# A change to a kernel

A Trainium2 kernel in Tile for eight cores. Each change is traced through the code before it is run; then its result is given, and at the end why.

## The inputs

From the reference program:

~~~python
kernel_name = 'mk_macaron_d2_jaxref_r4_27bbb6'
~~~

The reference program's inputs, by name, type and shape, before any split over the cores:

~~~text
L0_attn_x: bfloat16 [4, 1024, 256]
L0_attn_W: bfloat16 [32, 256]
L0_attn_b: bfloat16 [32]
L0_ffn_w_gate: bfloat16 [704, 256]
L0_ffn_w_up: bfloat16 [704, 256]
L0_ffn_w_down: bfloat16 [256, 704]
L1_attn_w_attn: bfloat16 [768, 256]
L1_attn_b_attn: bfloat16 [768]
L1_attn_w_proj: bfloat16 [256, 256]
L1_attn_b_proj: bfloat16 [256]
L1_ffn_gate_w: bfloat16 [256, 8]
L1_ffn_gate_b: bfloat16 [8]
L1_ffn_sw1: bfloat16 [1, 256, 512]
L1_ffn_sb1: bfloat16 [1, 512]
L1_ffn_sw2: bfloat16 [1, 256, 256]
L1_ffn_sb2: bfloat16 [1, 256]
L1_ffn_rw1: bfloat16 [8, 256, 512]
L1_ffn_rb1: bfloat16 [8, 512]
L1_ffn_rw2: bfloat16 [8, 256, 256]
L1_ffn_rb2: bfloat16 [8, 256]
~~~

## The kernel

This version passes the check below. Parts that the changes do not touch are left out, as marked.

~~~python
from contextlib import ExitStack
import numpy as np
import concourse.bass as bass
from concourse import mybir
from concourse.libnrt import (
    TRN2_NUM_CORES_PER_NODE,
    PhysicalAddress,
    get_dma_mask_from_physical,
    logical_to_physical_core_id,
)
BF = mybir.dt.bfloat16
F16 = mybir.dt.float16
F32 = mybir.dt.float32
I32 = mybir.dt.int32
AF = mybir.ActivationFunctionType
ALU = mybir.AluOpType
AX = mybir.AxisListType
NODE = TRN2_NUM_CORES_PER_NODE
GROUP = [list(range(8))]
BN = 44
WSC = 256.0
XSC = 16.0
HSC = 4.0
def input_shard_spec():
    return {
        "L0_attn_x": (("core_a", "core_b"), None, None),
        "L0_ffn_w_down": (("core_a", "core_b", "hbm"), None),
    }
def _arms():
    same = all(
        logical_to_physical_core_id(i, 0, trn_type="TRN2")
        == logical_to_physical_core_id(i, 1, trn_type="TRN2")
        for i in range(NODE)
    )
    return NODE if same else 4 * NODE
def _route(arm, rank):
    base = arm.logical - arm.logical % 8
    dst = logical_to_physical_core_id(base + rank, arm.node_id_4, trn_type="TRN2")
    pa = PhysicalAddress.from_phys(dst)
    mask = get_dma_mask_from_physical(int(arm) % NODE, dst)
    return pa, mask
def kernel(tc, ins, outs):
    nc = tc.nc
    with ExitStack() as st:
        _Kernel(tc, nc, ins, outs[0], st).run()
class _Kernel:
    def __init__(self, tc, nc, ins, out, st):
        self.rot = 0
        self.tc, self.nc, self.ins, self.out = tc, nc, ins, out
        self.keep = st.enter_context(tc.tile_pool(name="keep", bufs=1))
        self.st = st
        self.dram = st.enter_context(tc.tile_pool(name="dr", bufs=1, space=bass.MemoryType.DRAM))
    def weave(self, tasks):
        done, live = set(), [list(t) for t in tasks]
        while live:
            for t in list(live):
                if not set(t[2]) <= done:
                    continue
# ... lines 59 to 63 left out
                except StopIteration:
                    live.remove(t)
                    done.add(t[0])
    def big(self, name="big"):
        return self.psum.tile([128, 2, 512], F32, name=name, tag="big", bufs=2)
    def cv(self, name="cv"):
        return self.psum.tile([128, 2, 512], F32, name=name, tag="cv", bufs=1)
    def any3(self, name):
        self.rot = (self.rot + 1) % 3
        return self.cv(name) if self.rot == 2 else self.big(name)
    def sm(self, shape=(128, 512), dt=F32, name="sm"):
        return self.psum.tile(list(shape), dt, name=name, tag="sm", bufs=self.nsm)
    def w(self, shape, dt, tag, bufs=2):
        return self.work.tile(list(shape), dt, name=tag, tag=tag, bufs=bufs)
    def k(self, shape, dt, name):
        return self.keep.tile(list(shape), dt, name=name)
    def phase(self, name):
        s = ExitStack()
        self.nsm = 4 if name == "a" else 2
        self.psum = s.enter_context(self.tc.tile_pool(
            name="ps" + name, bufs=2, space=bass.MemoryType.PSUM, reuse_waits="tile"))
        self.kp = s.enter_context(self.tc.tile_pool(name="kp" + name, bufs=1, reuse_waits="tile"))
        self.work = s.enter_context(self.tc.tile_pool(name="wk" + name, bufs=2, reuse_waits="tile"))
        return s
    def kk(self, shape, dt, name):
        return self.kp.tile(list(shape), dt, name=name)
    def load(self):
        nc, ins = self.nc, self.ins
        warm = self.k([1, 8], F32, "warm")
        nc.vector.memset(warm[:], 0.0)
        nc.scalar.activation(warm[:], warm[:], AF.Silu)
        pid = nc.sync.partition_id()
        par = pid % 2
        x = ins["L0_attn_x"]
        self.xin = self.kk([128, 4, 256], BF, "xin")
        wg = ins["L0_ffn_w_gate"][:, :].rearrange("(b j) k -> j b k", j=16)
        wu = ins["L0_ffn_w_up"][:, :].rearrange("(b j) k -> j b k", j=16)
        self.wgu_raw = self.kk([88, 2, 256], BF, "wgu_raw")
        for m, src in enumerate((wg, wu)):
            for i in range(2):
                nc.sync.dma_start(
                    out=self.wgu_raw[i * 44:(i + 1) * 44, m, :],
                    in_=src[bass.ds(pid * 2 + i, 1), :, :].rearrange("o b k -> (o b) k"),
                )
        self.wd_raw = self.kk([128, 176], BF, "wd_raw")
        for a in range(4):
            nc.scalar.dma_start(
                out=self.wd_raw[a * 32:(a + 1) * 32, :],
                in_=ins["L0_ffn_w_down"][:, a * 176:(a + 1) * 176],
            )
        nc.sync.dma_start(
            out=self.xin[:, 0:2, :], in_=x[0, bass.ds(par * 256, 256), :].rearrange("(t p) c -> p t c", p=128)
        )
        nc.sync.dma_start(
            out=self.xin[:, 2:4, :], in_=x[0, bass.ds(768 - par * 256, 256), :].rearrange("(t p) c -> p t c", p=128)
        )
        ident = np.eye(128, dtype=np.float32)
        kk = np.arange(128)[:, None]
        qq = np.arange(128)[None, :]
        mask = ((kk <= qq) & ~((qq % 2 == 1) & (kk == qq - 1))).astype(np.float32)
        flags = np.zeros((2, 128, 4), np.float32)
        for p in range(2):
            flags[p, :, 0] = p
            flags[p, :, 1] = 1 - p
        sel = np.zeros((128, 1024), np.float32)
        for e in range(8):
            sel[e, e * 128:(e + 1) * 128] = 1
        bones = np.zeros((128, 4), np.float32)
        for h in range(4):
            bones[h * 32:h * 32 + 16, h] = 1
        tab = nc.inline_tensor(np.concatenate([ident, mask, bones], 1), name="tab_const")
        ftab = nc.inline_tensor(flags, name="flag_const")
        stab = nc.inline_tensor(sel[:8], name="sel_const")
        tabs = self.kk([128, 260], F32, "tabs")
        nc.scalar.dma_start(out=tabs[:], in_=tab[:, :])
        self.flags = self.k([128, 4], F32, "flags")
        nc.sync.dma_start(
            out=self.flags[:], in_=ftab[bass.ds(par, 1), :, :].rearrange("o p c -> (o p) c")
        )
        self.par, self.npar = self.flags[:, 0:1], self.flags[:, 1:2]
        self.idf = tabs[:, 0:128]
        self.id16 = self.k([128, 128], F16, "id16")
        self.idb = self.k([128, 128], BF, "idb")
        self.mask = self.k([128, 128], BF, "mask")
        self.bones = self.k([128, 4], F16, "bones")
        nc.vector.tensor_copy(self.id16[:], tabs[:, 0:128])
        nc.gpsimd.tensor_copy(self.idb[:], tabs[:, 0:128])
        nc.gpsimd.tensor_copy(self.mask[:], tabs[:, 128:256])
        nc.gpsimd.tensor_copy(self.bones[:], tabs[:, 256:260])
        self.ones = self.k([1, 512], BF, "ones")
        nc.vector.memset(self.ones[:], 1.0)
        self.zrow = self.k([1, 128], BF, "zrow")
        nc.vector.memset(self.zrow[:], 0.0)
        self.nhalf = self.k([128, 8], F32, "nhalf")
        nc.vector.memset(self.nhalf[:], -0.5)
        self.sel = self.k([8, 8, 128], F16, "sel")
        nc.gpsimd.dma_start(out=self.sel[:].rearrange("p a b -> p (a b)"), in_=stab[:, :])
        self.cw_raw = self.kk([32, 256], BF, "cw_raw")
        nc.scalar.dma_start(out=self.cw_raw[:], in_=ins["L0_attn_W"][:, :])
        self.cb = self.k([1, 32], BF, "cb")
        nc.scalar.dma_start(out=self.cb[:], in_=ins["L0_attn_b"][:].unsqueeze(0))
        self.gw = self.k([128, 2, 8], BF, "gw")
# ... lines 166 to 176 left out
        ba = ins["L1_attn_b_attn"]
        nc.sync.dma_start(
            out=self.bpad[:, :, :, 0:16],
            in_=ba[0:512].rearrange("(o g h d) -> o g h d", o=1, g=8, h=4),
        )
        self.bv = self.k([128, 2], BF, "bv")
        nc.sync.dma_start(out=self.bv[:], in_=ba[512:768].rearrange("(c p) -> p c", p=128))
        self.bp = self.k([1, 256], BF, "bp")
        nc.sync.dma_start(out=self.bp[:], in_=ins["L1_attn_b_proj"][:].unsqueeze(0))
        zero = self.kk([128, 324], F16, "zero")
        nc.vector.memset(zero[:], 0.0)
        self.band = []
        for t in range(2):
            b = self.dram.tile([2, 20736], F16, name=f"band{t}")
            nc.scalar.dma_start(out=b[:].rearrange("a (p n) -> (a p) n", n=324), in_=zero[:])
            self.band.append(b)
        self.res = self.k([128, 4, 256], F32, "res")
    def load_late(self):
        nc, ins = self.nc, self.ins
        gate = self.wdn[0:1, 0, 0:1]
        self.w1 = self.k([128, 9, 2, 512], BF, "w1")
# ... lines 198 to 210 left out
        nc.sync.dma_start(out=self.wp_raw[:], in_=ins["L1_attn_w_proj"][:, :].rearrange("(n p) c -> p n c", p=128))
    def ln_stats(self, srcs):
        nc = self.nc
        n = len(srcs)
        mv = self.w([128, n, 2], F32, f"lnmv{n}", 3)
        for i, s in enumerate(srcs):
            st = self.w([128, 6], F32, "lnst", 4)
            nc.vector.bn_stats(st[:], s)
            nc.vector.bn_aggr(mv[:, i], st[:])
        ve = self.w([128, n], F32, f"lnve{n}", 3)
        rs = self.w([128, n], F32, f"lnrs{n}", 3)
        nb = self.w([128, n], F32, f"lnnb{n}", 3)
        nc.gpsimd.tensor_scalar(ve[:], mv[:, :, 1], 1e-5, None, ALU.add)
        nc.gpsimd.tensor_tensor(rs[:], ve[:], self.nhalf[:, 0:n], ALU.pow)
        nc.vector.scalar_tensor_tensor(nb[:], mv[:, :, 0], -1.0, rs[:], ALU.mult, ALU.mult)
        return [(rs[:, i:i + 1], nb[:, i:i + 1]) for i in range(n)]
    def apply(self, dst, src, sb):
        self.nc.scalar.activation(dst, src, AF.Identity, scale=sb[0], bias=sb[1])
    def exp01(self, dst, src, shape):
        nc = self.nc
        t = self.w(shape, F32, f"ex_t{shape[1]}")
        d = self.w(shape, F32, f"ex_d{shape[1]}")
        nc.scalar.activation(t[:], src, AF.Tanh, scale=0.5)
        nc.vector.tensor_scalar(d[:], t[:], -1.0, 1.0, ALU.mult, ALU.add)
        nc.vector.reciprocal(d[:], d[:])
        nc.vector.scalar_tensor_tensor(dst, t[:], 1.0, d[:], ALU.add, ALU.mult)
    def quant(self, src, p, nb, out, tag, floor=1e-12, sc=1.0, nudge=False, veng=None, oeng=None, nt=1):
        nc = self.nc
        veng, oeng = veng or nc.vector, oeng or nc.vector
        def bc(a):
            return a.unsqueeze(1).to_broadcast([p, 16, nb])
# ... lines 242 to 252 left out
        def qt(dt, tg, bufs=2):
            if n <= 256:
                t = self.w([128, 256], dt, tg + "s", bufs)[:, 0:n]
            else:
                t = self.w([128, 704], dt, tg, bufs)[:, 0:n]
            return t.rearrange("p (a b) -> p a b", b=nb)
# ... lines 259 to 271 left out
        def split(a):
            return a if nt == 1 else a.rearrange("p j (t b) -> p j t b", t=nt)
# ... lines 274 to 283 left out
        pt = self.sm((128, 2, 2, 128), F16, "wt")
# ... lines 285 to 298 left out
    def ffn_weights_down(self):
# ... lines 300 to 313 left out
        pt = self.sm((128, 6, 32), F16, "wt")
# ... lines 315 to 321 left out
        with tc.collective(replica_groups=GROUP, shared_outs=[self.wdn[:]], sems=1) as cc:
# ... lines 323 to 326 left out
            cc.wait_inc(cc.sems[0], 16, acquire=[self.wdn[:]])
    def ffn_in(self, src, res):
        nc = self.nc
        (sb,) = self.ln_stats([src])
# ... lines 331 to 335 left out
        pt = self.sm((128, 2, 128), F16, "fxt")
# ... lines 337 to 342 left out
        res.append(xt)
    def ffn_out(self, res, src, dst):
        nc = self.nc
        xt = res[0]
# ... lines 347 to 369 left out
        pt = self.sm((128, 6, 128), F16, "fht")
# ... lines 371 to 385 left out
        nc.vector.scalar_tensor_tensor(dst, po[:], 0.5 / (WSC * HSC), src, ALU.mult, ALU.add)
    def ffn(self, src, dst):
        res = []
        yield from self.ffn_in(src, res)
        yield
        yield from self.ffn_out(res, src, dst)
    def conv_setup(self):
        nc = self.nc
        pt = self.sm((128, 2, 32), BF, "cwt")
        for kc in range(2):
            nc.tensor.transpose(pt[:, kc, :], self.cw_raw[:, kc * 128:(kc + 1) * 128], self.idb[0:32, 0:32])
        self.cwT = self.k([128, 2, 32], BF, "cwT")
        nc.vector.tensor_copy(self.cwT[:], pt[:])
        self.cxn = self.kk([128, 4, 256], F16, "cxn")
        self.halo = self.kk([32, 2, 256], F16, "halo")
    def conv_ln(self, t):
        (sb,) = self.ln_stats([self.res[:, t, :]])
        self.apply(self.cxn[:, t, :], self.res[:, t, :], sb)
        yield
# ... lines 405 to 423 left out
    def conv(self, half):
        nc = self.nc
        xn = self.cxn
        ts = (2 * half, 2 * half + 1)
        pt = self.sm((128, 2, 2, 128), F16, "cxt")
# ... lines 429 to 431 left out
        xT = self.w([128, 2, 2, 128], F16, "cxT")
        nc.scalar.copy(xT[:], pt[:])
        yield
        pl = self.sm((128, 2, 32), F32, "cpl")[:]
# ... lines 436 to 439 left out
        mx = self.w([128, 2], F32, "cmx")
        nc.vector.tensor_reduce(mx[:], pl, op=ALU.max, axis=AX.X)
        lg = self.w([128, 2, 32], F32, "clg")
        nc.vector.tensor_tensor(lg[:], pl, mx[:].unsqueeze(2).to_broadcast([128, 2, 32]), ALU.subtract)
        ex = self.w([128, 2, 32], F32, "cex")
        self.exp01(ex[:].rearrange("p t k -> p (t k)"), lg[:].rearrange("p t k -> p (t k)"), [128, 64])
        yield
        sm = self.w([128, 2], F32, "csm")
        nc.vector.tensor_reduce(sm[:], ex[:], op=ALU.add, axis=AX.X)
        rc = self.w([128, 2], F32, "crc")
        nc.vector.reciprocal(rc[:], sm[:])
        wt = self.w([128, 2, 32], F16, "cw")
        nc.vector.tensor_tensor(wt[:], ex[:], rc[:].unsqueeze(2).to_broadcast([128, 2, 32]), ALU.mult)
        b = self.band[half]
        nc.sync.dma_start(out=b[:, 0:128 * 161].rearrange("t (l c) -> l t c", c=161)[:, :, 0:32], in_=wt[:])
        yield
        bd = self.w([128, 2, 160], F16, "cband")
        nc.sync.dma_start(out=bd[:], in_=b[:, 0:128 * 160].rearrange("t (l c) -> l t c", c=160))
        yield
        yield
        pt = self.sm((128, 2, 2, 128), F16, "cbt")
        bT = self.w([128, 2, 2, 128], F16, "cbT")
        for i in range(2):
            nc.tensor.transpose(pt[:, i, 0, :], bd[:, i, 0:128], self.id16[:])
            nc.tensor.transpose(pt[0:32, i, 1, :], bd[:, i, 128:160], self.id16[:])
        nc.scalar.copy(bT[:, :, 0, :], pt[:, :, 0, :])
        nc.vector.tensor_copy(bT[0:32, :, 1, :], pt[0:32, :, 1, :])
        yield
        for i, t in enumerate(ts):
            po = self.sm((128, 256), F32, "cpo")
            nxt = self.halo[:, half, :] if i else xn[0:32, t + 1, :]
            nc.tensor.matmul(po[:], bT[:, i, 0, :], xn[:, t, :], start=True, stop=False)
            nc.tensor.matmul(po[:], bT[0:32, i, 1, :], nxt, start=False, stop=True)
            nc.vector.tensor_tensor(self.res[:, t, :], po[:], self.res[:, t, :], ALU.add)
    def moe_setup(self):
        nc = self.nc
        pt = self.sm((128, 36), BF, "b1t")
        nc.tensor.transpose(pt[:], self.b1_raw[:], self.idb[0:36, 0:36])
        self.b1 = self.k([128, 36], F32, "b1")
        nc.vector.tensor_copy(self.b1[:], pt[:])
    def route(self, ts, xT, cwT):
        nc = self.nc
        n = len(ts)
        sb = self.ln_stats([self.res[:, t, :] for t in ts])
        c1 = self.cv("mt")
        pl = c1[:, 1, 0:n * 8].rearrange("p (t e) -> p t e", t=n)
        for i, t in enumerate(ts):
            xf = self.w([128, 256], F32, "mxf")
            self.apply(xf[:], self.res[:, t, :], sb[i])
            xh = self.w([128, 2, 256], F16, "mxh")
            nc.vector.tensor_copy(xh[:, 0, :], xf[:])
            nc.vector.tensor_tensor(xh[:, 1, :], xf[:], xh[:, 0, :], ALU.subtract)
            pt = self.big("mtt")[:].bitcast(F16)[:, 0, 0:512].rearrange("p (i c t) -> p i c t", i=2, c=2)
            for k in range(2):
                for kc in range(2):
                    nc.tensor.transpose(pt[:, k, kc, :], xh[:, k, kc * 128:(kc + 1) * 128], self.id16[:])
            xl = self.w([128, 2, 128], F16, "mxl")
            nc.scalar.copy(xT[:, :, i * 128:(i + 1) * 128], pt[:, 0])
            nc.vector.tensor_copy(xl[:], pt[:, 1])
            for kc in range(2):
                nc.tensor.matmul(pl[:, i], xT[:, kc, i * 128:(i + 1) * 128], self.gw[:, kc, :], start=kc == 0, stop=False)
                nc.tensor.matmul(pl[:, i], xl[:, kc, :], self.gw[:, kc, :], start=False, stop=False)
            nc.tensor.matmul(pl[:, i], self.ones[:, 0:128], self.gb[:], start=False, stop=True)
        lg = self.w([128, 4, 8], F32, "mlg")[:, 0:n]
        nc.vector.tensor_copy(lg, pl)
        top = self.w([128, 4, 8], F32, "mtop")[:, 0:n]
        for i in range(n):
            nc.vector.max(top[:, i], lg[:, i])
        ls = self.w([128, 4, 8], F32, "mls")[:, 0:n]
        nc.vector.tensor_tensor(ls, lg, top[:, :, 0:1].to_broadcast([128, n, 8]), ALU.subtract)
        ex = self.w([128, 4, 8], F32, "mex")[:, 0:n]
        self.exp01(ex.rearrange("p t e -> p (t e)"), ls.rearrange("p t e -> p (t e)"), [128, n * 8])
        sm = self.w([128, 4], F32, "msm")[:, 0:n]
        nc.vector.tensor_reduce(sm, ex, op=ALU.add, axis=AX.X)
        rc = self.w([128, 4], F32, "mrc")[:, 0:n]
        nc.vector.reciprocal(rc, sm)
        cwm = self.w([128, 4, 8], F32, "mcwm")[:, 0:n]
        nc.vector.tensor_tensor(cwm, lg, top[:, :, 1:2].to_broadcast([128, n, 8]), ALU.is_ge)
        nc.vector.tensor_tensor(ex, ex, rc.unsqueeze(2).to_broadcast([128, n, 8]), ALU.mult)
        cw = self.w([128, 4, 8], F16, "mcw")[:, 0:n]
        nc.vector.tensor_tensor(cw, cwm, ex, ALU.mult)
        pc = c1[:].bitcast(F16)[0:8, 0, 0:n * 128]
        for i in range(n):
            nc.tensor.transpose(pc[:, i * 128:(i + 1) * 128], cw[:, i], self.id16[:])
        nc.vector.tensor_copy(cwT[0:8], pc)
    def moe(self, ts, final, dst):
        nc = self.nc
        n = len(ts)
        N = n * 128
        xT = self.w([128, 2, 512], F16, "mxT", 2)[:, :, 0:N]
        cwT = self.w([9, 512], F16, "mcwT", 2)[:, 0:N]
        nc.gpsimd.memset(cwT, 1.0)
        self.route(ts, xT, cwT)
        na = (n + 1) // 2
        acc = [self.sm((128, 2, 256), F32, "macc") for _ in range(na)]
        for a in acc:
            nc.tensor.matmul(
                a[:].rearrange("p a b -> p (a b)"), self.zrow[:], self.ones[:], start=True, stop=False
            )
        for e in (8, 0, 1, 2, 3, 4, 5, 6, 7):
            h = self.w([128, 2, 512], F16, "mh", 3)
            hs = h if e == 8 else self.w([128, 2, 512], F16, "mhs", 3)
            for j in range(2):
                ps = self.any3("mab")
                for m in range(2):
                    f0 = m * 256 + j * 128
                    for kc in range(2):
                        nc.tensor.matmul(
                            ps[:, m, 0:N], self.w1[:, e, kc, f0:f0 + 128], xT[:, kc, :], start=kc == 0, stop=kc == 1
                        )
                sa = self.w([128, 512], F16, "msa", 4)[:, 0:N]
                nc.scalar.activation(sa, ps[:, 0, 0:N], AF.Silu, bias=self.b1[:, e * 4 + j:e * 4 + j + 1])
                nc.vector.scalar_tensor_tensor(
                    h[:, j, 0:N], ps[:, 1, 0:N], self.b1[:, e * 4 + 2 + j:e * 4 + 3 + j], sa, ALU.add, ALU.mult
                )
                if e < 8:
                    nc.gpsimd.tensor_tensor(hs[:, j, 0:N], h[:, j, 0:N], cbs[:, e, 0:N], ALU.mult)
            if e == 8:
                cbs = self.w([128, 8, 512], F16, "mcbs", 1)
                for g in range(4):
                    pb = self.any3("mcb")
                    for i in range(2):
                        nc.tensor.matmul(
                            pb[:, i, 0:N], self.sel[:, 2 * g + i, :], cwT[0:8, :], start=True, stop=True
                        )
                    nc.scalar.copy(cbs[:, 2 * g:2 * g + 2, 0:N], pb[:, :, 0:N])
            for i in range(n):
                for j in range(2):
                    nc.tensor.matmul(
                        acc[i // 2][:, i % 2, :], hs[:, j, i * 128:(i + 1) * 128], self.w2[:, e, j, :],
                        start=False, stop=False,
                    )
        for i in range(n):
            nc.tensor.matmul(
                acc[i // 2][:, i % 2, :], cwT[:, i * 128:(i + 1) * 128], self.b2[:], start=False, stop=i % 2 == 1,
            )
        for i, t in enumerate(ts):
            nc.vector.scalar_tensor_tensor(
                dst[:, t, :], acc[i // 2][:, i % 2, :], 0.5, self.res[:, t, :], ALU.mult, ALU.add
            )
    def attn_setup(self):
        nc = self.nc
        self.wqk = self.k([128, 2, 8, 128], BF, "wqk")
        nc.gpsimd.memset(self.wqk[:], 0.0)
        self.wv = self.k([128, 2, 256], BF, "wv")
        self.wp = self.k([128, 2, 256], BF, "wp")
        for kc in range(2):
            for i in range(3):
                pt = self.sm((128, 2, 128), BF, "wat")
                for s in range(2):
                    nc.tensor.transpose(pt[:, s, :], self.wa_raw[:, 2 * i + s, kc * 128:(kc + 1) * 128], self.idb[:])
                if i < 2:
                    for s in range(2):
# ... lines 593 to 595 left out
                        )
                else:
                    nc.vector.tensor_copy(self.wv[:, kc, :], pt[:].rearrange("p a b -> p (a b)"))
            pt = self.sm((128, 2, 128), BF, "wat")
            for s in range(2):
                nc.tensor.transpose(pt[:, s, :], self.wp_raw[:, s, kc * 128:(kc + 1) * 128], self.idb[:])
            nc.vector.tensor_copy(self.wp[:, kc, :], pt[:].rearrange("p a b -> p (a b)"))
        self.vaf = self.k([128, 2176], BF, "va")
        nc.gpsimd.memset(self.vaf[:].bitcast(I32), 0x3F803F80)
        self.va = self.vaf[:].rearrange("p (a b c) -> p a b c", a=8, b=16)
        pt = self.sm((128, 8), F32, "wab")
        for g in range(8):
            nc.tensor.matmul(
                pt[:, g:g + 1], self.bpad[:, g].rearrange("p h d -> p (h d)"), self.ones[:, 0:1], start=True, stop=True
            )
        self.bqk = self.k([128, 8], F32, "bqk")
        nc.vector.tensor_copy(self.bqk[:], pt[:])
        bvb = self.k([128, 2, 128], BF, "bvb")
        nc.vector.tensor_copy(bvb[:], self.bv[:].unsqueeze(2).to_broadcast([128, 2, 128]))
        po = self.sm((128, 256), F32, "wpb")
        nc.tensor.matmul(po[:], self.ones[:, 0:128], self.bp[:], start=True, stop=False)
        for kc in range(2):
            nc.tensor.matmul(po[:], bvb[:, kc, :], self.wp[:, kc, :], start=False, stop=kc == 1)
        self.bpb = self.k([128, 256], F32, "bpb")
        nc.vector.tensor_copy(self.bpb[:], po[:])
    def proj_qk(self, dst, g8, xT, n):
        nc = self.nc
        ps = self.any3("qk")
        for kc in range(2):
            nc.tensor.matmul(ps[:, 0, 0:n], self.wqk[:, kc, g8, :], xT[:, kc, :], start=kc == 0, stop=kc == 1)
        nc.vector.tensor_scalar(dst, ps[:, 0, 0:n], self.bqk[:, g8:g8 + 1], None, ALU.add)
    def proj_v(self, slot, xT):
        nc = self.nc
        ps = self.any3("v")
        for kc in range(2):
            nc.tensor.matmul(ps[:, 0, 0:256], xT[:, kc, :], self.wv[:, kc, :], start=kc == 0, stop=kc == 1)
        nc.vector.tensor_copy(self.va[:, slot, :, 0:16], ps[:, 0, 0:256].rearrange("p (h d) -> p h d", d=16))
    def attention(self):
        nc, tc = self.nc, self.tc
        xT = self.kk([128, 2, 512], F16, "axT")
        sb = self.ln_stats([self.res[:, t, :] for t in range(4)])
        for t in range(4):
            xn = self.w([128, 256], F16, "axn")
            self.apply(xn[:], self.res[:, t, :], sb[t])
            pt = self.sm((128, 2, 128), F16, "axt")
            for kc in range(2):
                nc.tensor.transpose(pt[:, kc, :], xn[:, kc * 128:(kc + 1) * 128], self.id16[:])
            nc.scalar.copy(xT[:, :, t * 128:(t + 1) * 128], pt[:])
        peer = self.kk([128, 2, 512], F16, "apeer")
        with tc.collective(replica_groups=GROUP, shared_outs=[peer[:]], sems=1, stream="pair") as cc:
            for arm in tc.SwitchCoreId([mybir.EngineType.Pool], n=_arms()):
                pa, m = _route(arm, (arm.logical % 8) ^ 1)
                cc.remote_dma(
                    peer[:].rearrange("p a b -> p (a b)"), xT[:].rearrange("p a b -> p (a b)"),
                    remote_sem=cc.sems[0], pid=pa.pnc, routing_id=pa.rid, dma_engine_mask=m,
                )
                cc.wait_inc(cc.sems[0], bin(m).count("1"), acquire=[peer[:]])
        q = self.kk([128, 4, 512], F16, "aq")
        kx = self.kk([128, 4, 1024], F16, "ak")
        for g in range(4):
            self.proj_qk(q[:, g, :], g, xT[:], 512)
            self.proj_qk(kx[:, g, 0:512], 4 + g, xT[:], 512)
        for t in range(4):
            self.proj_v(t, xT[:, :, t * 128:(t + 1) * 128])
        pk = self.kk([128, 2, 512], F16, "apk")
        tmp = self.w([128, 2, 256], F16, "atmp", 1)
        nc.vector.tensor_copy(pk[:, :, 0:256], peer[:, :, 0:256])
        nc.vector.tensor_scalar(tmp[:], peer[:, :, 0:256], self.par, None, ALU.mult)
        nc.vector.scalar_tensor_tensor(pk[:, :, 256:512], peer[:, :, 256:512], self.npar, tmp[:], ALU.mult, ALU.add)
        for g in range(4):
            self.proj_qk(kx[:, g, 512:1024], 4 + g, pk[:], 512)
        for t in range(4):
            self.proj_v(4 + t, pk[:, :, t * 128:(t + 1) * 128])
        qx = self.kk([128, 4, 256], F16, "aqx")
        tm2 = self.w([128, 4, 256], F16, "atm2", 1)
        nc.vector.tensor_scalar(tm2[:], q[:, :, 0:256], self.par, None, ALU.mult)
        nc.vector.scalar_tensor_tensor(qx[:], q[:, :, 256:512], self.npar, tm2[:], ALU.mult, ALU.add)
        y = self.kk([128, 4, 4, 4, 16], F16, "ay")
        for t in range(4):
            nc.gpsimd.tensor_tensor(self.res[:, t, :], self.res[:, t, :], self.bpb[:], ALU.add)
        slots = (
            (q, 0, 0, 0, True),
            (q, 256, 256, 2, True),
            (q, 256, 0, 2, False),
            (q, 256, 512, 2, False),
            (qx, 0, 768, 4, False),
        )
        yps = {}
        def open_group(g):
            yp = self.sm((128, 6, 4, 17), F32, "yp")
            nc.tensor.matmul(
                yp[:].rearrange("p t h d -> p (t h d)"), self.zrow[:], self.ones[:, 0:408], start=True, stop=False
            )
            yps[g] = yp
        def score(g, which):
            yp = yps[g]
            for si in which:
                qt, q0, k0, yt, diag = slots[si]
                for hp in range(2):
                    ps = self.any3("s")
                    for i in range(2):
                        r = (hp * 2 + i) * 32
                        nc.tensor.matmul(
                            ps[:, i, 0:256], kx[r:r + 32, g, k0:k0 + 128], qt[r:r + 32, g, q0:q0 + 256],
                            start=True, stop=True,
                        )
                        if diag:
                            nc.tensor.matmul(
                                ps[:, i, 256:384], kx[r:r + 32, g, k0 + 128:k0 + 256],
                                qt[r:r + 32, g, q0 + 128:q0 + 256], start=True, stop=True,
                            )
                        else:
                            nc.tensor.matmul(
                                ps[:, i, 256:512], kx[r:r + 32, g, k0 + 128:k0 + 256],
                                qt[r:r + 32, g, q0:q0 + 256], start=True, stop=True,
                            )
                    n = 384 if diag else 512
                    p = self.w([128, 2, 512], BF, "ap", 4)
                    nc.scalar.activation(p[:, :, 0:n], ps[:, :, 0:n], AF.Exp, scale=0.25)
                    if diag:
                        pm = p[:].rearrange("p h (b q) -> p h b q", q=128)[:, :, 0:3:2, :]
                        mb = self.mask[:].unsqueeze(1).to_broadcast([128, 2, 128])
                        for i in range(2):
                            nc.vector.tensor_tensor(pm[:, i], pm[:, i], mb, ALU.mult)
                    for i in range(2):
                        h = hp * 2 + i
                        parts = ((0, 0, 0), (0, 1, 128), (1, 1, 256)) if diag else (
                            (0, 0, 0), (0, 1, 128), (1, 0, 256), (1, 1, 384))
                        for kt, qi, c in parts:
                            fin = si == 4 and h == 3 and kt == 1 and qi == 1
                            nc.tensor.matmul(
                                yp[:, yt + qi, h, :], p[:, i, c:c + 128], self.va[:, k0 // 128 + kt, g * 4 + h, :],
                                start=False, stop=fin,
                            )
        def close(g):
            yp = yps[g]
            yc = self.w([128, 4, 4, 17], F32, "yc")
            yx = self.w([128, 2, 4, 17], F32, "yx")
            nc.vector.tensor_copy(yx[:], yp[:, 4:6])
            nc.vector.scalar_tensor_tensor(yc[:, 0:2], yx[:], self.par, yp[:, 0:2], ALU.mult, ALU.add)
            nc.vector.scalar_tensor_tensor(yc[:, 2:4], yx[:], self.npar, yp[:, 2:4], ALU.mult, ALU.add)
            rc = self.w([128, 4, 4], F32, "yrc")
            nc.vector.reciprocal(rc[:], yc[:, :, :, 16])
            nc.vector.tensor_tensor(
                y[:, :, g], yc[:, :, :, 0:16], rc[:].unsqueeze(3).to_broadcast([128, 4, 4, 16]), ALU.mult
            )
        open_group(0)
        score(0, (0, 1, 2))
        open_group(1)
        score(1, (0, 1, 2))
        score(0, (3, 4))
        close(0)
        score(1, (3, 4))
        close(1)
        for g in (2, 3):
            open_group(g)
            score(g, (0, 1, 2, 3, 4))
            close(g)
        for t in range(4):
            pt = self.sm((128, 2, 128), F16, "yt")
            yf = y[:, t].rearrange("p g h d -> p (g h d)")
            for kc in range(2):
                nc.tensor.transpose(pt[:, kc, :], yf[:, kc * 128:(kc + 1) * 128], self.id16[:])
            yT = self.w([128, 2, 128], F16, "yT")
            nc.vector.tensor_copy(yT[:], pt[:])
            po = self.sm((128, 256), F32, "ypo")
            for kc in range(2):
                nc.tensor.matmul(po[:], yT[:, kc, :], self.wp[:, kc, :], start=kc == 0, stop=kc == 1)
            nc.vector.tensor_tensor(self.res[:, t, :], po[:], self.res[:, t, :], ALU.add)
    def run(self):
        nc, tc = self.nc, self.tc
        ph = self.phase("a")
        self.load()
        x, r = self.xin, self.res
        xa = [[] for _ in range(4)]
        self.weave([("w", self.ffn_weights(), (), 0), ("d", self.ffn_weights_down(), (), 1)]
                   + [(f"x{t}", self.ffn_in(x[:, t, :], xa[t]), (), 2 + i) for i, t in enumerate((0, 2, 1, 3))])
        self.load_late()
        self.conv_setup()
        def late():
            yield
            self.moe_setup()
            self.attn_setup()
        tasks = []
        for i, t in enumerate((0, 2, 1, 3)):
            tasks.append((f"f{t}", self.ffn_out(xa[t], x[:, t, :], r[:, t, :]), (), i))
        for t in (0, 2, 1, 3):
            tasks.append((f"l{t}", self.conv_ln(t), (f"f{t}",), 0))
        tasks.append(("swap", self.halo_swap(), ("l0", "l2"), 0))
        tasks.append(("c0", self.conv(0), ("l0", "l1", "swap"), 0))
        tasks.append(("c1", self.conv(1), ("l2", "l3", "swap"), 0))
        for t in range(4):
            tasks.append((f"g{t}", self.ffn(r[:, t, :], r[:, t, :]), (f"c{t // 2}",), t % 2))
        tasks.append(("late", late(), ("c1",), 6))
        self.weave(tasks)
        ph.close()
        ph = self.phase("b")
        self.moe((0, 1, 2, 3), False, r)
        self.attention()
        self.ob = self.kk([128, 4, 256], BF, "ob")
        gat = self.kk([128, 8, 4, 256], BF, "gat")
        nc.gpsimd.memset(gat[:].rearrange("p a b c -> p (a b c)").bitcast(F32), 0.0)
        self.moe((0, 1, 2, 3), True, self.ob)
        with tc.collective(replica_groups=GROUP, shared_outs=[gat[:]], sems=1, stream="fin") as cc:
            for arm in tc.SwitchCoreId([mybir.EngineType.Pool], n=_arms()):
                rank = arm.logical % 8
                pa, m = _route(arm, 0)
                cc.remote_dma(
                    gat[:, rank].rearrange("p a b -> p (a b)"), self.ob[:].rearrange("p a b -> p (a b)"),
                    remote_sem=cc.sems[0], pid=pa.pnc, routing_id=pa.rid, dma_engine_mask=m,
                )
                if rank == 0:
                    tot = 0
                    base = arm.logical - arm.logical % 8
                    me = int(arm) % NODE
                    for r in range(8):
                        src = logical_to_physical_core_id(base + r, arm.node_id_4, trn_type="TRN2")
                        tot += bin(get_dma_mask_from_physical(src, me)).count("1")
                    cc.wait_inc(cc.sems[0], tot, acquire=[gat[:]])
        for r in range(8):
            b, par = r // 2, r % 2
            for half, start in ((0, par * 256), (1, 768 - par * 256)):
                eng = nc.sync if half == 0 else nc.scalar
                eng.dma_start(
                    out=self.out[b, start:start + 256, :].rearrange("(t p) c -> p t c", p=128),
                    in_=gat[:, r, half * 2:half * 2 + 2, :],
                )
        ph.close()
~~~

## The check

Each version is built for the chip and then run in the instruction-level simulator with its race detector on. The run must end, and the outputs must be finite and agree with the reference within bounds. A version can fail by a data race, a semaphore race, a deadlock, NaN or inf, wrong values, a read of memory that it has not written, or a refusal by the build. The simulator fills memory that was never written with NaN and refuses most reads of bytes that still belong to an earlier tile. Tile gives a tile its slot at its first write; tiles of one tag take their slots in the order in which the code first writes them, while other ready work may be reordered; a deadlock over slots is found when the kernel is built. The race detector takes semaphore waits and drains, with what follows from them, as order. Queue order serves between TensorE's matmuls and transposes, except in the row-tile case below; on another engine it does not order a compute instruction's write after an earlier compute instruction's read, whatever the distance. It also counts as data races, when nothing orders them, two engines on one PSUM bank and 32-partition quadrant, reads included; two matmuls from different row tiles of one tiling mode into one bank and quadrant; and two Pool instructions in which different Q7 cores both read or both write the same 16 partitions, the cores being counted from each operand's start partition. A wait on an engine's compute instruction covers its earlier compute instructions. Most reads of SBUF or PSUM bytes last written under another tensor's name are refused, padding included.

## Change 1, to the kernel above

~~~diff
--- before.py
+++ after.py
@@ -46,6 +46,7 @@
 class _Kernel:
     def __init__(self, tc, nc, ins, out, st):
         self.rot = 0
+        self.flip = False
         self.tc, self.nc, self.ins, self.out = tc, nc, ins, out
         self.keep = st.enter_context(tc.tile_pool(name="keep", bufs=1))
         self.st = st
@@ -94,6 +95,7 @@
         nc.scalar.activation(warm[:], warm[:], AF.Silu)
         pid = nc.sync.partition_id()
         par = pid % 2
+        self.parreg = par
         x = ins["L0_attn_x"]
         self.xin = self.kk([128, 4, 256], BF, "xin")
         wg = ins["L0_ffn_w_gate"][:, :].rearrange("(b j) k -> j b k", j=16)
@@ -145,15 +147,16 @@
         self.id16 = self.k([128, 128], F16, "id16")
         self.idb = self.k([128, 128], BF, "idb")
         self.mask = self.k([128, 128], BF, "mask")
-        self.bones = self.k([128, 4], F16, "bones")
+        self.bones = self.k([128, 4], BF, "bones")
         nc.vector.tensor_copy(self.id16[:], tabs[:, 0:128])
         nc.gpsimd.tensor_copy(self.idb[:], tabs[:, 0:128])
         nc.gpsimd.tensor_copy(self.mask[:], tabs[:, 128:256])
         nc.gpsimd.tensor_copy(self.bones[:], tabs[:, 256:260])
         self.ones = self.k([1, 512], BF, "ones")
         nc.vector.memset(self.ones[:], 1.0)
-        self.zrow = self.k([1, 128], BF, "zrow")
-        nc.vector.memset(self.zrow[:], 0.0)
+        self.zmat = self.k([128, 128], BF, "zmat")
+        nc.vector.memset(self.zmat[:], 0.0)
+        self.zrow = self.zmat[0:1, :]
         self.nhalf = self.k([128, 8], F32, "nhalf")
         nc.vector.memset(self.nhalf[:], -0.5)
         self.sel = self.k([8, 8, 128], F16, "sel")
@@ -477,15 +480,15 @@
         nc.tensor.transpose(pt[:], self.b1_raw[:], self.idb[0:36, 0:36])
         self.b1 = self.k([128, 36], F32, "b1")
         nc.vector.tensor_copy(self.b1[:], pt[:])
-    def route(self, ts, xT, cwT):
+    def route_x(self, ts, xT, acc):
         nc = self.nc
         n = len(ts)
-        sb = self.ln_stats([self.res[:, t, :] for t in ts])
-        c1 = self.cv("mt")
-        pl = c1[:, 1, 0:n * 8].rearrange("p (t e) -> p t e", t=n)
+        pl = self.cv("mt")[:, 1, 0:n * 8].rearrange("p (t e) -> p t e", t=n)
+        lg = self.w([128, 4, 8], F32, "mlg")[:, 0:n]
         for i, t in enumerate(ts):
+            (sb,) = self.ln_stats([self.res[:, t, :]])
             xf = self.w([128, 256], F32, "mxf")
-            self.apply(xf[:], self.res[:, t, :], sb[i])
+            self.apply(xf[:], self.res[:, t, :], sb)
             xh = self.w([128, 2, 256], F16, "mxh")
             nc.vector.tensor_copy(xh[:, 0, :], xf[:])
             nc.vector.tensor_tensor(xh[:, 1, :], xf[:], xh[:, 0, :], ALU.subtract)
@@ -493,15 +496,21 @@
             for k in range(2):
                 for kc in range(2):
                     nc.tensor.transpose(pt[:, k, kc, :], xh[:, k, kc * 128:(kc + 1) * 128], self.id16[:])
-            xl = self.w([128, 2, 128], F16, "mxl")
+            xl = self.w([128, 2, 128], F16, "mxl", 4)
             nc.scalar.copy(xT[:, :, i * 128:(i + 1) * 128], pt[:, 0])
             nc.vector.tensor_copy(xl[:], pt[:, 1])
+            for _ in range(0):
+                nc.tensor.matmul(
+                    acc[0][:].rearrange("p a b -> p (a b)"), self.zmat[:], self.w1[:, 8, 0, :], start=False, stop=False
+                )
             for kc in range(2):
                 nc.tensor.matmul(pl[:, i], xT[:, kc, i * 128:(i + 1) * 128], self.gw[:, kc, :], start=kc == 0, stop=False)
                 nc.tensor.matmul(pl[:, i], xl[:, kc, :], self.gw[:, kc, :], start=False, stop=False)
             nc.tensor.matmul(pl[:, i], self.ones[:, 0:128], self.gb[:], start=False, stop=True)
-        lg = self.w([128, 4, 8], F32, "mlg")[:, 0:n]
         nc.vector.tensor_copy(lg, pl)
+        return lg
+    def route_w(self, lg, n):
+        nc = self.nc
         top = self.w([128, 4, 8], F32, "mtop")[:, 0:n]
         for i in range(n):
             nc.vector.max(top[:, i], lg[:, i])
@@ -518,10 +527,7 @@
         nc.vector.tensor_tensor(ex, ex, rc.unsqueeze(2).to_broadcast([128, n, 8]), ALU.mult)
         cw = self.w([128, 4, 8], F16, "mcw")[:, 0:n]
         nc.vector.tensor_tensor(cw, cwm, ex, ALU.mult)
-        pc = c1[:].bitcast(F16)[0:8, 0, 0:n * 128]
-        for i in range(n):
-            nc.tensor.transpose(pc[:, i * 128:(i + 1) * 128], cw[:, i], self.id16[:])
-        nc.vector.tensor_copy(cwT[0:8], pc)
+        return cw
     def moe(self, ts, final, dst):
         nc = self.nc
         n = len(ts)
@@ -529,13 +535,14 @@
         xT = self.w([128, 2, 512], F16, "mxT", 2)[:, :, 0:N]
         cwT = self.w([9, 512], F16, "mcwT", 2)[:, 0:N]
         nc.gpsimd.memset(cwT, 1.0)
-        self.route(ts, xT, cwT)
         na = (n + 1) // 2
         acc = [self.sm((128, 2, 256), F32, "macc") for _ in range(na)]
         for a in acc:
             nc.tensor.matmul(
-                a[:].rearrange("p a b -> p (a b)"), self.zrow[:], self.ones[:], start=True, stop=False
-            )
+                a[:].rearrange("p a b -> p (a b)"), self.zrow, self.ones[:], start=True, stop=False
+            )
+        lg = self.route_x(ts, xT, acc)
+        cw = self.route_w(lg, n)
         for e in (8, 0, 1, 2, 3, 4, 5, 6, 7):
             h = self.w([128, 2, 512], F16, "mh", 3)
             hs = h if e == 8 else self.w([128, 2, 512], F16, "mhs", 3)
@@ -556,6 +563,10 @@
                     nc.gpsimd.tensor_tensor(hs[:, j, 0:N], h[:, j, 0:N], cbs[:, e, 0:N], ALU.mult)
             if e == 8:
                 cbs = self.w([128, 8, 512], F16, "mcbs", 1)
+                pc = self.any3("mct")[:].bitcast(F16)[0:8, 0, 0:n * 128]
+                for i in range(n):
+                    nc.tensor.transpose(pc[:, i * 128:(i + 1) * 128], cw[:, i], self.id16[:])
+                nc.vector.tensor_copy(cwT[0:8], pc)
                 for g in range(4):
                     pb = self.any3("mcb")
                     for i in range(2):
@@ -623,7 +634,11 @@
         ps = self.any3("qk")
         for kc in range(2):
             nc.tensor.matmul(ps[:, 0, 0:n], self.wqk[:, kc, g8, :], xT[:, kc, :], start=kc == 0, stop=kc == 1)
-        nc.vector.tensor_scalar(dst, ps[:, 0, 0:n], self.bqk[:, g8:g8 + 1], None, ALU.add)
+        self.flip = not self.flip
+        if self.flip:
+            nc.vector.tensor_scalar(dst, ps[:, 0, 0:n], self.bqk[:, g8:g8 + 1], None, ALU.add)
+        else:
+            nc.scalar.activation(dst, ps[:, 0, 0:n], AF.Identity, bias=self.bqk[:, g8:g8 + 1])
     def proj_v(self, slot, xT):
         nc = self.nc
         ps = self.any3("v")
@@ -652,24 +667,27 @@
                 cc.wait_inc(cc.sems[0], bin(m).count("1"), acquire=[peer[:]])
         q = self.kk([128, 4, 512], F16, "aq")
         kx = self.kk([128, 4, 1024], F16, "ak")
-        for g in range(4):
+        qx = self.kk([128, 4, 256], F16, "aqx")
+        pk = self.kk([128, 2, 512], F16, "apk")
+        sq = self.kk([128, 12, 512], BF, "asq")
+        def own(g):
             self.proj_qk(q[:, g, :], g, xT[:], 512)
             self.proj_qk(kx[:, g, 0:512], 4 + g, xT[:], 512)
-        for t in range(4):
-            self.proj_v(t, xT[:, :, t * 128:(t + 1) * 128])
-        pk = self.kk([128, 2, 512], F16, "apk")
-        tmp = self.w([128, 2, 256], F16, "atmp", 1)
-        nc.vector.tensor_copy(pk[:, :, 0:256], peer[:, :, 0:256])
-        nc.vector.tensor_scalar(tmp[:], peer[:, :, 0:256], self.par, None, ALU.mult)
-        nc.vector.scalar_tensor_tensor(pk[:, :, 256:512], peer[:, :, 256:512], self.npar, tmp[:], ALU.mult, ALU.add)
-        for g in range(4):
+            nc.gpsimd.tensor_tensor(sq[:, g], q[:, g, :], q[:, g, :], ALU.mult)
+            nc.gpsimd.tensor_tensor(sq[:, 4 + g], kx[:, g, 0:512], kx[:, g, 0:512], ALU.mult)
+        def other(g):
             self.proj_qk(kx[:, g, 512:1024], 4 + g, pk[:], 512)
-        for t in range(4):
-            self.proj_v(4 + t, pk[:, :, t * 128:(t + 1) * 128])
-        qx = self.kk([128, 4, 256], F16, "aqx")
-        tm2 = self.w([128, 4, 256], F16, "atm2", 1)
-        nc.vector.tensor_scalar(tm2[:], q[:, :, 0:256], self.par, None, ALU.mult)
-        nc.vector.scalar_tensor_tensor(qx[:], q[:, :, 256:512], self.npar, tm2[:], ALU.mult, ALU.add)
+            nc.gpsimd.tensor_tensor(sq[:, 8 + g], kx[:, g, 512:1024], kx[:, g, 512:1024], ALU.mult)
+            tm2 = self.w([128, 256], F16, "atm2", 2)
+            nc.vector.tensor_scalar(tm2[:], q[:, g, 0:256], self.par, None, ALU.mult)
+            nc.vector.scalar_tensor_tensor(qx[:, g, :], q[:, g, 256:512], self.npar, tm2[:], ALU.mult, ALU.add)
+        def blend():
+            tmp = self.w([128, 2, 256], F16, "atmp", 1)
+            nc.vector.tensor_copy(pk[:, :, 0:256], peer[:, :, 0:256])
+            nc.vector.tensor_scalar(tmp[:], peer[:, :, 0:256], self.par, None, ALU.mult)
+            nc.vector.scalar_tensor_tensor(
+                pk[:, :, 256:512], peer[:, :, 256:512], self.npar, tmp[:], ALU.mult, ALU.add
+            )
         y = self.kk([128, 4, 4, 4, 16], F16, "ay")
         for t in range(4):
             nc.gpsimd.tensor_tensor(self.res[:, t, :], self.res[:, t, :], self.bpb[:], ALU.add)
@@ -684,7 +702,7 @@
         def open_group(g):
             yp = self.sm((128, 6, 4, 17), F32, "yp")
             nc.tensor.matmul(
-                yp[:].rearrange("p t h d -> p (t h d)"), self.zrow[:], self.ones[:, 0:408], start=True, stop=False
+                yp[:].rearrange("p t h d -> p (t h d)"), self.zrow, self.ones[:, 0:408], start=True, stop=False
             )
             yps[g] = yp
         def score(g, which):
@@ -739,18 +757,34 @@
             nc.vector.tensor_tensor(
                 y[:, :, g], yc[:, :, :, 0:16], rc[:].unsqueeze(3).to_broadcast([128, 4, 4, 16]), ALU.mult
             )
+        own(0)
+        for t in range(4):
+            self.proj_v(t, xT[:, :, t * 128:(t + 1) * 128])
         open_group(0)
         score(0, (0, 1, 2))
+        own(1)
         open_group(1)
         score(1, (0, 1, 2))
+        blend()
+        other(0)
+        for t in range(4):
+            self.proj_v(4 + t, pk[:, :, t * 128:(t + 1) * 128])
         score(0, (3, 4))
         close(0)
+        other(1)
+        own(2)
+        other(2)
         score(1, (3, 4))
         close(1)
-        for g in (2, 3):
-            open_group(g)
-            score(g, (0, 1, 2, 3, 4))
-            close(g)
+        own(3)
+        other(3)
+        open_group(2)
+        score(2, (0, 1, 2, 3, 4))
+        close(2)
+        bad = self.guard(sq)
+        open_group(3)
+        score(3, (0, 1, 2, 3, 4))
+        close(3)
         for t in range(4):
             pt = self.sm((128, 2, 128), F16, "yt")
             yf = y[:, t].rearrange("p g h d -> p (g h d)")
@@ -762,6 +796,71 @@
             for kc in range(2):
                 nc.tensor.matmul(po[:], yT[:, kc, :], self.wp[:, kc, :], start=kc == 0, stop=kc == 1)
             nc.vector.tensor_tensor(self.res[:, t, :], po[:], self.res[:, t, :], ALU.add)
+    def guard(self, sq):
+        nc = self.nc
+        gp = self.any3("gd")
+        gm = gp[:, 0, 0:192].rearrange("p (i t h) -> p i t h", i=12, t=4)
+        for i in range(12):
+            for t in range(4):
+                nc.tensor.matmul(gm[:, i, t], sq[:, i, t * 128:(t + 1) * 128], self.bones[:], start=True, stop=True)
+        mx = self.w([128, 2], F32, "gmx", 1)
+        nc.vector.tensor_reduce(mx[:, 0:1], gp[:, 0, 0:64], op=ALU.max, axis=AX.X)
+        nc.vector.tensor_reduce(mx[:, 1:2], gp[:, 0, 64:192], op=ALU.max, axis=AX.X)
+        for i in range(2):
+            nc.tensor.transpose(gp[0:1, 1, i * 128:(i + 1) * 128], mx[:, i:i + 1], self.idf)
+        m1 = self.w([1, 2], F32, "gm1", 1)
+        nc.vector.tensor_reduce(
+            m1[:], gp[0:1, 1, 0:256].rearrange("p (i t) -> p i t", i=2), op=ALU.max, axis=AX.X
+        )
+        pr = self.w([1, 1], F32, "gpr", 1)
+        nc.vector.tensor_tensor(pr[:], m1[:, 0:1], m1[:, 1:2], ALU.mult)
+        bad = self.w([1, 1], I32, "gbad", 1)
+        nc.vector.tensor_scalar(bad[:], pr[:], (4.0 * 75.0) ** 2, None, ALU.is_ge)
+        return bad
+    def safe_attention(self, q, kx, y):
+        nc = self.nc
+        low = np.arange(256)
+        causal = (low[None, :] <= low[:, None]) & ~((low[:, None] % 2 == 1) & (low[None, :] == low[:, None] - 1))
+        vis = np.zeros((2, 512, 1024), bool)
+        for p in range(2):
+            vis[p, 0:256, 0:256] = causal
+            vis[p, 256:512, 256:512] = causal
+            vis[p, 256:512, 0:256] = True
+            vis[p, 256:512, 512:768] = True
+            vis[p, (256 if p == 0 else 0):(512 if p == 0 else 256), 768:1024] = True
+        table = nc.inline_tensor(np.where(vis, 0, -1e30).astype(np.float32), name="vis_const")
+        for t in range(4):
+            mk = self.w([128, 1024], F32, "zmask", 1)
+            nc.sync.dma_start(
+                out=mk[:],
+                in_=table[bass.ds(self.parreg, 1), t * 128:(t + 1) * 128, :].rearrange("o p c -> (o p) c"),
+            )
+            for h in range(16):
+                g, r = h // 4, (h % 4) * 32
+                ps = self.big("zs")
+                for i in range(2):
+                    nc.tensor.matmul(
+                        ps[:, i, :], q[r:r + 32, g, t * 128:(t + 1) * 128], kx[r:r + 32, g, i * 512:(i + 1) * 512],
+                        start=True, stop=True,
+                    )
+                sc = self.w([128, 1024], F32, "zsc", 1)
+                nc.vector.tensor_tensor(sc[:], ps[:].rearrange("p a b -> p (a b)"), mk[:], ALU.add)
+                mx = self.w([128, 1], F32, "zmx", 2)
+                nc.vector.tensor_reduce(mx[:], sc[:], op=ALU.max, axis=AX.X)
+                nc.vector.tensor_scalar(mx[:], mx[:], -0.25, None, ALU.mult)
+                p = self.w([128, 1024], BF, "zp", 1)
+                nc.scalar.activation(p[:], sc[:], AF.Exp, scale=0.25, bias=mx[:])
+                pt = self.sm((128, 8, 128), BF, "zpt")
+                for c in range(8):
+                    nc.tensor.transpose(pt[:, c, :], p[:, c * 128:(c + 1) * 128], self.idb[:])
+                pT = self.w([128, 8, 128], BF, "zpT", 1)
+                nc.vector.tensor_copy(pT[:], pt[:])
+                yp = self.sm((128, 17), F32, "zy")
+                for c in range(8):
+                    nc.tensor.matmul(yp[:], pT[:, c, :], self.va[:, c, h, :], start=c == 0, stop=c == 7)
+                rc = self.w([128, 1], F32, "zrc", 2)
+                nc.vector.reciprocal(rc[:], yp[:, 16:17])
+                nc.vector.tensor_scalar(y[:, t, g, h % 4, :], yp[:, 0:16], rc[:], None, ALU.mult)
     def run(self):
         nc, tc = self.nc, self.tc
         ph = self.phase("a")
~~~

### Trace

1. The hunks, in order.
- `__init__`: adds `self.flip`.
- `load`: stores `self.parreg`; `bones` changes from F16 to BF; `zrow` becomes row 0 of a [128,128] BF `zmat` in `keep`.
- `route` splits into `route_x` (cv tag, `mlg`, `mxl` with 4 buffers, per-tile `ln_stats`) and `route_w`.
- `moe`: the `macc` openers move before `route_x`; the `cw` transposes move into the `e == 8` branch, on an `any3` tile.
- `proj_qk`: alternates VectorE and ScalarE evacuation.
- `attention`: `own`, `other`, `blend`; a new `sq` [128,12,512] BF; a new order of projections and scores.
- `guard(sq)`: new matmuls, reductions, transposes and scalars. `safe_attention` is defined.

2. `self.zrow = self.zmat[0:1, :]`. Who writes it? `nc.vector.memset(self.zmat[:], 0.0)` covers all 128 rows, and the pool is `keep`, which lasts through both phases. The openers now pass `self.zrow`, an access pattern [1,128] with K=1 against `self.ones[:]` [1,512]; the shapes agree.

3. `bones` in BF. `nc.gpsimd.tensor_copy(self.bones[:], tabs[:, 256:260])` casts ones and zeros, which is exact. Its only printed consumer is `guard`, where the other operand `sq` is BF too. It lives in `keep`, so reading it in phase b is in order.

4. `moe` slots. Phase b has `nsm = 2`. With n=4, `na=2`, so the two `macc` tiles take both `sm` slots. Does `route_x` ask for a third? It takes `self.cv("mt")` and `self.big("mtt")` only. The `e` loop uses `any3`, so cv or big. No `sm` is requested until the accumulators have been read.

Can cv (one buffer) cycle? `pl` is last read by `nc.vector.tensor_copy(lg, pl)`, issued before the first `any3`. If `any3` picks cv next, it waits on that copy, whose inputs do not need the new tile. `pc` is one `any3` tile read by `nc.vector.tensor_copy(cwT[0:8], pc)` before the four `mcb` tiles. No cycle there.

5. PSUM accumulation in `route_x`. For i=0 the `pl[:, 0]` group is start, then four more matmuls including the `gb` row. For i=1 the next start clears the bits of that bank, but group 0 is already complete. At i=3 the same holds. The `macc` banks are other tiles. `for _ in range(0)` issues nothing, so `acc` is untouched by it. `pc` has 8 partitions and 4 × 128 F16, 1 KiB of one bank; fits.

6. `mlg` is first written after the loop; `route_w(lg, n)` reads it under that same tile. `ln_stats([one])` gives `lnmv1`, `lnrs1`, `lnnb1` with three buffers; each iteration's `apply` consumes its own. A later tile simply waits on an earlier `apply`.

7. `proj_qk` on ScalarE: `nc.scalar.activation(dst, ps[:, 0, 0:n], AF.Identity, bias=self.bqk[:, g8:g8 + 1])` reads PSUM and writes F16 SBUF with a [128,1] bias. The Trainium skill (ScalarE: Activation LUTs) gives exactly func(scale·in + bias), with a per-partition pointer bias. The value equals the VectorE form.

8. Reordered attention: is every score operand written first?
- `score(0,(0,1,2))` needs `q[0]`, `kx[0, 0:512]` and va slots 0..3; `own(0)` and four `proj_v(t)` precede it.
- `score(1,(0,1,2))` follows `own(1)`.
- `score(0,(3,4))` needs `kx[0,512:1024]`, `qx[0]` and va 4..7: `blend()`, `other(0)` and `proj_v(4 + t)` come before.
- `score(1,(3,4))` comes after `other(1)`.
- Groups 2 and 3: `own(2)`, `other(2)`, `own(3)`, `other(3)` all precede their openers.

`yp` slots: groups 0 and 1 hold both `sm` slots, `close(0)` and `close(1)` free them, then 2 and 3 follow. The projections use `any3`, so they do not compete for `sm`.

9. `sq` writes: for g=0, indices 0, 4, 8; for g=3, indices 3, 7, 11. All 12 rows of [128,512] are written before `guard`, which runs after `other(3)`. The Pool operands are SBUF only. The tile adds 12 KiB per partition; the total cannot be formed because parts of `load` and `load_late` are left out.

10. `guard`, first half. `gp` is one two-bank `any3` tile. `gm[:, i, t]` covers columns (i·4+t)·4 up to +4: i=0,t=0 gives 0..3; i=11,t=3 gives 188..191. Each matmul is a complete group, so the bit clears do no harm. Columns 0:64 are i=0..3 (the q rows), 64:192 the k rows. Both reductions read written columns. `mx` [128,2] F32 is then complete.

11. `guard`, second half: `nc.tensor.transpose(gp[0:1, 1, i * 128:(i + 1) * 128], mx[:, i:i + 1], self.idf)`. Shapes: input [128,1], identity [128,128] F32, output [1,128] F32; these agree. Who owns the bytes of `self.idf`?

The line is `self.idf = tabs[:, 0:128]`, and `tabs = self.kk([128, 260], F32, "tabs")`. `kk` draws from `self.kp`, which `phase("a")` opened as pool `kpa`. `load()` ran inside that phase. `run` then executes `ph.close()` and `ph = self.phase("b")`, making a new `kp`. `guard` is called from `attention()`, in phase b. No hunk changes the `tabs` line or rebinds `idf`. The load-time copies `id16` and `idb` do live in `keep`, but they are not what this call names.

12. What is in those bytes by then? The printed order in `kpa` begins `xin` (2048 B), `wgu_raw` (1024 B), `wd_raw` (352 B), then `tabs` (1040 B), near offset 3.4 KiB if allocation is in order. Phase b's `kk` tiles begin with `axT` (2 KiB) and `apeer` (2 KiB), followed by `aq`, `ak`, `aqx`, `apk` and `asq`, all F16 or BF and far larger than `kpa`'s start. If `kpb` reuses `kpa`'s range, the identity's bytes have been overwritten by `apeer` or another tile. Even if other pools land there, `tabs` was given up at the close. The read is therefore of a tile whose storage has ended, with bytes last written under another name.

13. Could it surface otherwise? If Tile made the release of `tabs` wait for this late reader, a phase-b tile over its bytes would wait on `guard`, which itself needs `sq`: a slot cycle. The printed lines do not decide which acts first.

14. Remaining places. `m1`, `pr` and `bad` are [1,·] VectorE operations on written values; `bad` has no consumer. `safe_attention` is never called, so its tables and `parreg` add nothing.

15. Weighing. The routing, slots and score order hold up. The fault is the read of `self.idf` after phase a's pool was closed; it lies on every schedule. The forecast is a refused read of bytes belonging to another tile, with a build-time slot deadlock as the lesser alternative.

Verdict before the run: it reads memory that it has not written, or goes out of bounds (chance of passing: 6 in 100).

### Result

The version deadlocked.

~~~text
concourse.bass_interp.DeadlockException: Deadlock detected!
Tile axt_2719 (needed by I-2720, InstMatmult from kernel.py::657) is waiting for a slot of tag 'sm' of pool 'psb' (bufs=2); all of that tag's slots are held by axt_2707, axt_2713.
If the tiles on a line above must be live at the same time, raise bufs= for their tag or give some of them another tag.
Core 0, ins I-2249, BassTilePoolBoundary (release boundary of pool kpa) from kernel.py::890 deadlocked waiting for instruction I-4408, InstMatmult from kernel.py::810 to complete in instruction I-2249
Core 0, ins I-2249, BassTilePoolBoundary (release boundary of pool kpa) from kernel.py::890 deadlocked waiting for instruction I-4409, InstMatmult from kernel.py::810 to complete in instruction I-2249
Core 0, ins I-2249, BassTilePoolBoundary (release boundary of pool kpa) from kernel.py::890 deadlocked waiting for instruction I-5645, BassTileRelease from test.py::544 to start in instruction I-2249
Core 0, ins I-2254, BassTilePoolBoundary (alloc boundary of pool kpb) from kernel.py::86 deadlocked waiting for instruction I-2249, BassTilePoolBoundary (release boundary of pool kpa) from kernel.py::890 to start in instruction I-2254
Core 0, ins I-2710, InstTensorCopy from kernel.py::658 deadlocked waiting for instruction I-2254, BassTilePoolBoundary (alloc boundary of pool kpb) from kernel.py::86 to complete in instruction I-2710
Core 0, ins I-2716, InstTensorCopy from kernel.py::658 deadlocked waiting for instruction I-2254, BassTilePoolBoundary (alloc boundary of pool kpb) from kernel.py::86 to complete in instruction I-2716
Core 0, ins I-2721, InstMatmult from kernel.py::657 deadlocked waiting for instruction I-2720, InstMatmult from kernel.py::657 to start in instruction I-2721
Core 0, ins I-2722, InstTensorCopy from kernel.py::658 deadlocked waiting for instruction I-2720, InstMatmult from kernel.py::657 to complete in instruction I-2722
[cut]
~~~

## Trying a fix

Step 11 found the reader and step 13 its ordering cycle: boundary I-2249 of `kpa` waits for transposes I-4408 and I-4409, I-2254 of `kpb` waits for it, so copies I-2710 and I-2716 into `xT` cannot free the two `sm` slots. The identity needs storage in `keep`.

~~~diff
--- before.py
+++ after.py
@@ -144,5 +144,7 @@
         )
         self.par, self.npar = self.flags[:, 0:1], self.flags[:, 1:2]
-        self.idf = tabs[:, 0:128]
+        idf = self.k([128, 128], F32, "idf")
+        nc.vector.tensor_copy(idf[:], tabs[:, 0:128])
+        self.idf = idf[:]
         self.id16 = self.k([128, 128], F16, "id16")
         self.idb = self.k([128, 128], BF, "idb")
~~~

Both transposes in `guard` now read a `keep` tile, so the last printed use of `tabs` falls inside phase a and the boundary of `kpa` no longer needs phase b. The copy keeps F32 and the same values. It adds 512 bytes per partition beside the 12 KiB of `asq`; the space total rests on left-out lines. That is a moderate risk; the printed dependencies otherwise close. Chance of passing: 83 in 100.

The patched version passed the check.

The run confirms that an identity in `keep` closes the cycle and that the new attention order and the added 512 bytes per partition pass the check; the patched version was not run on a chip. It cures the fault and keeps the guard's code. `bad` still has no consumer and `safe_attention` is never called, so their values were not put to any use. The printed lines show no other phase-b reader of a `kpa` tile.

## Why change 1 failed

The release of a pool waits for every traced reader of its tiles, and the allocation of a later pool on its bytes waits for that release. A reader of the old pool that also needs a tile of such a later pool therefore closes a circle. Here the two transposes of `guard` read `self.idf` from `kpa` and `mx`, which is reduced from matmuls over `sq`, a tile of `kpb`. The rule comes from the boundary lines of the message. Before the change, no printed line of phase b read `self.idf` or any other slice of `tabs`; phase b used `self.id16`, which is a `keep` tile.

On a chip. The build stops while the instructions are being ordered, so no program exists and nothing reaches a chip.

The trace in hindsight. Step 11 found the right line, but step 12 went on as though the pool close freed the bytes at once: "`tabs` was given up at the close". That was assumed. A tile's release depends on all its accessors, so a later traced reader holds the pool back and nothing is overwritten.

Step 13 put the question, then left it with "The printed lines do not decide which acts first", and step 15 ranked the refused read above the deadlock. The printed check says that a deadlock over slots is found when the kernel is built, which comes before any simulated read. Step 13's picture of one phase-b tile waiting over the bytes of `tabs` is also too narrow: the message shows the whole `kpb` alloc boundary waiting.

Step 12's offsets bear on nothing here. The patched version passed, so no second fault that the check finds lay behind the first. The steps that cleared the moved openers, the slots and the score order (4, 5 and 8) hold.

To carry over. When a change adds a read in a later phase, trace the operand to the pool that holds it. If that pool was closed before, its release waits for the new reader, and a reader that depends on the tiles of a later pool on its bytes makes a cycle at build time.
